# A change to a kernel

A Trainium2 kernel in Tile. Each change is traced through the code before it is run; then its result is given, and at the end why.

## The inputs

The reference program's inputs, by name, type and shape:

~~~text
x: float32 [16, 128, 256]
ctx_512: float32 [16, 128, 128]
itok_BxS2xS_0_7: int32 [16, 128, 128]
L0_attn_W_Q: float32 [16, 256, 64]
L0_attn_b_Q: float32 [16, 64]
L0_attn_W_K: float32 [16, 256, 64]
L0_attn_b_K: float32 [16, 64]
L0_attn_W_V: float32 [16, 256, 64]
L0_attn_b_V: float32 [16, 64]
L0_attn_W_O: float32 [16, 64, 256]
L0_attn_b_O: float32 [256]
L0_xattn_proj_in: float32 [8, 512, 256]
L0_xattn_proj_out: float32 [8, 256, 512]
L0_ffn_router_w: float32 [256, 16]
L0_ffn_wg_r: float32 [16, 256, 64]
L0_ffn_wu_r: float32 [16, 256, 64]
L0_ffn_wd_r: float32 [16, 64, 256]
L0_ffn_wg_s: float32 [2, 256, 128]
L0_ffn_wu_s: float32 [2, 256, 128]
L0_ffn_wd_s: float32 [2, 128, 256]
L1_attn_Wqkv: float32 [256, 768]
L1_attn_Wproj: float32 [256, 256]
L1_attn_bproj: float32 [256]
L1_xattn_Wq: float32 [256, 256]
L1_xattn_bq: float32 [256]
L1_xattn_Wk: float32 [128, 256]
L1_xattn_bk: float32 [256]
L1_xattn_Wv: float32 [128, 256]
L1_xattn_bv: float32 [256]
L1_xattn_Wo: float32 [256, 256]
L1_xattn_bo: float32 [256]
L1_ffn_gate_w: float32 [8, 256]
L1_ffn_gate_b: float32 [8]
L1_ffn_rms_w: float32 [8]
L1_ffn_w1: float32 [8, 256, 512]
L1_ffn_b1: float32 [8, 512]
L1_ffn_w2: float32 [8, 512, 256]
L1_ffn_b2: float32 [8, 256]
~~~

## The kernel

This version passes the check below. Lines that stand in the diff are not repeated here, as marked.

~~~python
from contextlib import ExitStack
import concourse.bass as bass
import concourse.tile as tile
from concourse import mybir
from concourse.masks import make_identity
from concourse._compat import with_exitstack
F32 = mybir.dt.float32
I32 = mybir.dt.int32
AF = mybir.ActivationFunctionType
ALU = mybir.AluOpType
AX = mybir.AxisListType
P = 128
D = 256
KC = D // P
NB = 16
GB = 4
NG = NB // GB
T = GB * P
NH = 16
LAG = 2
EPS = 1e-5
EPS_RMS = 2.0 ** -23
@with_exitstack
def kernel_body(ctx: ExitStack, tc: tile.TileContext, a: dict, out: bass.AP):
    nc = tc.nc
    cp = ctx.enter_context(tc.tile_pool(name="const", bufs=1))
    wp = ctx.enter_context(tc.tile_pool(name="weights", bufs=3))
# ... lines 28 to 33 stand in the diff
        return ps.tile([P, T], F32, tag=tag, name=f"ps{tag}")
    def load_x(g):
        x = xp.tile([P, GB, D], F32, tag="x", name="x")
        nc.sync.dma_start(
            out=x, in_=a["x"][g * GB:(g + 1) * GB].rearrange("b p d -> p b d")
        )
        return x
    def load_w(pool, name, *parts):
        w = pool.tile([P, 2048], F32, tag=pool.name, name=name)
        views, at = [], 0
        for part in parts:
            p_, r, c = part.shape
            v = w[:, at:at + r * c].rearrange("p (r c) -> p r c", r=r)
            nc.sync.dma_start(out=v, in_=part)
            views.append(v)
            at += r * c
        return views if len(views) > 1 else views[0]
    first = ExitStack()
    f1 = first.enter_context(tc.tile_pool(name="first1", bufs=4))
    f3 = first.enter_context(tc.tile_pool(name="first3", bufs=1))
    fz = first.enter_context(tc.tile_pool(name="firstz", bufs=4))
    f2 = first.enter_context(tc.tile_pool(name="first2", bufs=2))
    xs = [load_x(0)]
    wq0 = load_w(f1, "wq0", a["L0_attn_W_Q"])
    wk0 = load_w(f1, "wk0", a["L0_attn_W_K"])
    wv0 = load_w(f1, "wv0", a["L0_attn_W_V"])
    xs += [load_x(g) for g in range(1, NG)]
    wo0 = load_w(f1, "wo0", a["L0_attn_W_O"])
    def load_expert0(e):
        return load_w(wp, f"we0_{e}", a["L0_xattn_proj_in"][e], a["L0_xattn_proj_out"][e])
    def load_expert1(e):
        return load_w(wp, f"we1_{e}", a["L1_ffn_w1"][e], a["L1_ffn_w2"][e])
    ident = cp.tile([P, P], F32, tag="ident", name="ident")
    make_identity(nc, ident)
    ones = cp.tile([P, P], F32, tag="ones", name="ones")
    nc.gpsimd.memset(ones, 1.0)
    mhalf = cp.tile([P, GB], F32, tag="mhalf", name="mhalf")
    nc.gpsimd.memset(mhalf, -0.5)
    def keep_where(t, pattern, base, mult, fill):
        nc.gpsimd.affine_select(
            out=t, in_=t, pattern=pattern, compare_op=ALU.is_ge,
            fill=fill, base=base, channel_multiplier=mult,
        )
    def masks(name, fill, width):
        got = []
        for kind, kept, other in (("m", 1.0, 0.0), ("a", 0.0, fill)):
            t = cp.tile([P, P], F32, tag=name + kind, name=name + kind)
            nc.gpsimd.memset(t, kept)
            if width is None:
                keep_where(t, [[-1, P]], 0, 1, other)
            else:
                keep_where(t, [[-1, P]], width, 1, other)
                keep_where(t, [[1, P]], width, -1, other)
            got.append(t)
        return got
    causal = masks("causal", -100000.0, None)
    band = masks("band", -1000000000.0, 8)
    half = cp.tile([P, 2], F32, tag="half", name="half")
    nc.gpsimd.memset(half, 1.0)
    keep_where(half, [[-64, 2]], 0, 1, 0.0)
    keep_where(half, [[64, 2]], 63, -1, 0.0)
    hm = cp.tile([P, 8], F32, tag="hm", name="hm")
    nc.gpsimd.memset(hm, 1.0)
    keep_where(hm, [[-16, 8]], 0, 1, 0.0)
    keep_where(hm, [[16, 8]], 15, -1, 0.0)
    order = cp.tile([P, GB, 16], F32, tag="order", name="order")
    nc.gpsimd.iota(
        order, pattern=[[0, GB], [1, 16]], base=-16, channel_multiplier=0,
        allow_small_or_imprecise_dtypes=True,
    )
    def const(name, shape, src, pool=None):
        t = (pool or cp).tile(shape, F32, tag=name, name=name)
        nc.gpsimd.dma_start(out=t, in_=src)
        return t
    def row(name, pool=None):
        n = a[name].shape[1]
        return const("r_" + name, [1, n], a[name], pool)
    def spread(name, pool=None):
        n = a[name].shape[1]
        return const("b_" + name, [P, n], a[name].to_broadcast([P, n]), pool)
    bq0 = const("bq0", [P, 8], a["L0_attn_b_Q"])
    bk0 = const("bk0", [P, 8], a["L0_attn_b_K"])
    bk0h = cp.tile([P, 2, 8], F32, tag="bk0h", name="bk0h")
    for h in range(2):
        nc.vector.tensor_scalar(bk0h[:, h, :], bk0, half[:, h:h + 1], None, ALU.mult)
    bv0 = spread("L0_attn_b_V", f3)
    bo0 = row("L0_attn_b_O", f3)
    ctxs = cp.tile([P, NB, P], F32, tag="ctx", name="ctx")
    nc.gpsimd.dma_start(out=ctxs, in_=a["ctx_512"].rearrange("b k s -> k b s"))
    rw = const("rw", [P, KC, 16], a["L0_ffn_router_w"])
    bp1 = row("L1_attn_bproj")
    bq1 = const("bq1", [P, KC], a["L1_xattn_bq"])
    bk1 = const("bk1", [P, KC], a["L1_xattn_bk"])
    bv1 = spread("L1_xattn_bv")
    bo1 = row("L1_xattn_bo")
    gw = const("gw", [P, KC, 8], a["L1_ffn_gate_w"])
    gb = row("L1_ffn_gate_b")
    rms = spread("L1_ffn_rms_w")
    b1 = const("b1", [P, 32], a["L1_ffn_b1"])
    b2 = const("b2", [8, D], a["L1_ffn_b2"])
# ... lines 134 to 140 stand in the diff
                )
            if c == 0:
                nc.vector.tensor_copy(xT[:, c, :], pt)
            else:
                nc.scalar.copy(xT[:, c, :], pt)
# ... lines 146 to 154 stand in the diff
            else:
                nc.vector.scalar_tensor_tensor(
                    out=r, in0=y, scalar=scale, in1=x[:, b, :],
                    op0=ALU.mult, op1=ALU.add,
                )
            st = sp.tile([P, 6], F32, tag="st", name="st")
            nc.vector.bn_stats(st, r)
            nc.vector.bn_aggr(self.mv[:, b, :], st)
        def done(self):
            ve = sp.tile([P, GB], F32, tag="ve", name="ve")
            nc.vector.tensor_scalar(ve, self.mv[:, :, 1], EPS, None, ALU.add)
            rstd = sp.tile([P, GB], F32, tag="rstd", name="rstd")
            nc.gpsimd.tensor_tensor(rstd, ve, mhalf, ALU.pow)
            for b in range(GB):
                nc.vector.tensor_scalar(
                    self.r[:, b, :], self.r[:, b, :],
                    self.mv[:, b, 0:1], rstd[:, b:b + 1], ALU.subtract, ALU.mult,
                )
            return self.r
    def project(pt, w, cols, xT):
        for c in range(KC):
            nc.tensor.matmul(
                pt, lhsT=w[:, c, cols], rhs=xT[:, c, :], start=c == 0, stop=c == KC - 1
            )
    def softmax(s, mask):
        if mask is not None:
            sm = p3.tile([P, 4, P], F32, tag="s", name="sm")
            wide = [m.unsqueeze(1).to_broadcast([P, 4, P]) for m in mask]
            nc.vector.tensor_tensor(sm, s, wide[0], ALU.mult)
            nc.gpsimd.tensor_tensor(sm, sm, wide[1], ALU.add)
            s = sm
        nmax = sp.tile([P, 4], F32, tag="nmax", name="nmax")
        nc.vector.tensor_reduce(nmax, s, AX.X, ALU.max, negate=True)
        e = p3.tile([P, 4, P], F32, tag="p", name="e")
        total = sp.tile([P, 4], F32, tag="total", name="total")
        for h in range(4):
            nc.scalar.activation(
                e[:, h, :], s[:, h, :], AF.Exp, bias=nmax[:, h:h + 1],
                accum_out=total[:, h:h + 1],
            )
# ... lines 195 to 201 stand in the diff
            nc.tensor.transpose(pt[:, h, :], e[:, h, :], ident)
# ... lines 203 to 209 stand in the diff
        nc.vector.tensor_tensor(
# ... lines 211 to 231 stand in the diff
        def project_quad(j):
            qT = p2.tile([P, 2, T], F32, tag="qT", name="qT")
            kT = f2.tile([P, 2, 2, T], F32, tag="kT", name="kT")
            v = p2.tile([P, GB, D], F32, tag="v", name="v")
# ... lines 236 to 256 stand in the diff
                            pv[:, i, :], lhsT=xT[:, c, (b + i) * P:(b + i + 1) * P],
                            rhs=wv0[:, c, cols], start=c == 0, stop=c == KC - 1,
                        )
                nc.vector.tensor_tensor(
# ... lines 261 to 271 stand in the diff
            for i in range(2):
                nc.tensor.matmul(
# ... lines 274 to 289 stand in the diff
                        po, lhsT=zT[c // 2][:, c % 2, b * P:(b + 1) * P], rhs=wo0[:, c, :],
# ... lines 291 to 297 stand in the diff
        zs = {}
        blocks = {}
        def scores(u):
# ... lines 301 to 307 stand in the diff
                )
                blocks[b, j // 2] = kb
            kb = blocks[b, j // 2]
            s = bank("S")
            nc.tensor.matmul(
                s, lhsT=qT[:, j // 2, at],
# ... lines 314 to 342 stand in the diff
            else:
# ... lines 344 to 361 stand in the diff
                        pv[:, i, :], lhsT=xT[:, c, (b + i) * P:(b + i + 1) * P],
# ... lines 363 to 387 stand in the diff
                    start=True, stop=True,
                )
# ... lines 390 to 403 stand in the diff
                got = nc.tensor.matmul(
                    acc[b], lhsT=held[:, b * P:(b + 1) * P], rhs=down(i),
                    start=i == 0 and start is None and b % 2 == 0, stop=i == n - 1,
                    skip_group_check=True,
                )
# ... lines 409 to 417 stand in the diff
        cx = ctxs[:, g * GB:(g + 1) * GB, :].rearrange("p b s -> p (b s)")
# ... lines 419 to 432 stand in the diff
            e, c = divmod(i, 4)
            if c == 0:
                w_exp0[e] = load_expert0(e)
            if i == 0:
                gates[0] = gate(0)
            if c == 1 and e < 7:
                gates[e + 1] = gate(e + 1)
            ph = bank("H")
            project(ph, w_exp0[e][0], slice(c * P, (c + 1) * P), xT)
            hT = p3.tile([P, T], F32, tag="hT", name="hT")
            nc.vector.scalar_tensor_tensor(
# ... lines 444 to 450 stand in the diff
        return norm.done()
    def small(tag, n=16):
        return p2.tile([P, GB, n], F32, tag=tag, name=tag)
    def narrow(tag):
# ... lines 455 to 468 stand in the diff
                    pl[:, b, :], lhsT=xT[:, c, b * P:(b + 1) * P], rhs=rw[:, c, :],
                    start=c == 0, stop=c == KC - 1,
                )
        nm = narrow("r_nm")
        nc.vector.tensor_reduce(nm, pl, AX.X, ALU.max, negate=True)
        pr = small("r_p")
        nc.vector.tensor_tensor(pr, pl, wide(nm, 16), ALU.add)
        nc.scalar.activation(pr, pr, AF.Exp)
        tot = narrow("r_t")
        nc.vector.tensor_reduce(tot, pr, AX.X, ALU.add)
        nc.vector.reciprocal(tot, tot)
        nc.vector.tensor_tensor(pr, pr, wide(tot, 16), ALU.mult)
        def best(p, k):
            m = narrow(f"r_m{k}")
            nc.vector.tensor_reduce(m, p, AX.X, ALU.max)
            at = small(f"r_at{k}")
            nc.vector.tensor_tensor(at, p, wide(m, 16), ALU.is_equal)
            nc.vector.tensor_tensor(at, at, order, ALU.mult)
            first = narrow(f"r_f{k}")
            nc.vector.tensor_reduce(first, at, AX.X, ALU.min)
            one = small(f"r_o{k}")
            nc.vector.tensor_tensor(one, at, wide(first, 16), ALU.is_equal)
            return m, one
        m1, o1 = best(pr, 1)
        rest = small("r_rest")
        nc.vector.scalar_tensor_tensor(
            out=rest, in0=o1, scalar=-2.0, in1=pr, op0=ALU.mult, op1=ALU.add
        )
        m2, o2 = best(rest, 2)
        den = narrow("r_den")
        nc.vector.tensor_tensor(den, m1, m2, ALU.add)
        nc.vector.tensor_scalar(den, den, 1e-9, None, ALU.add)
        nc.vector.reciprocal(den, den)
        for m, o in ((m1, o1), (m2, o2)):
# ... lines 503 to 518 stand in the diff
            cols = slice(j * P, (j + 1) * P)
            pg = bank("H")
# ... lines 521 to 545 stand in the diff
                nc.tensor.matmul(
# ... lines 547 to 552 stand in the diff
        nc.vector.tensor_tensor(sq, lo, lo, ALU.mult)
        ms = narrow("g_ms")
        nc.vector.tensor_reduce(ms, sq, AX.X, ALU.add)
        nc.vector.tensor_scalar(ms, ms, 0.125, EPS_RMS, ALU.mult, ALU.add)
        rs = narrow("g_rs")
        nc.gpsimd.tensor_tensor(rs, ms, mhalf, ALU.pow)
        nc.vector.tensor_tensor(lo, lo, wide(rs, 8), ALU.mult)
        nc.vector.tensor_tensor(
            lo, lo, rms.unsqueeze(1).to_broadcast([P, GB, 8]), ALU.mult
        )
        nm = narrow("g_nm")
# ... lines 564 to 570 stand in the diff
        nc.vector.tensor_scalar(den, g, 1e-6, None, ALU.add)
# ... lines 572 to 579 stand in the diff
            if c == 0:
                w_exp1[e] = load_expert1(e)
            ph = bank("H")
            project(ph, w_exp1[e][0], slice(c * P, (c + 1) * P), xT)
            hT = p3.tile([P, T], F32, tag="hT", name="hT")
            nc.scalar.activation(hT, ph, AF.Gelu, bias=b1[:, i:i + 1])
            return hT
        def biases(acc):
            nc.tensor.matmul(
# ... lines 589 to 642 stand in the diff
    def chunks(w):
        *lead, k, n = w.shape
        w = w.reshape(*lead, k // P, P, n)
        return np.swapaxes(w, -3, -2)
    def heads(w):
        return np.transpose(w, (1, 0, 2)).reshape(w.shape[1], -1)
    o = {k: v[k] for k in ("x", "ctx_512", "itok_BxS2xS_0_7")}
    for k in ("W_Q", "W_K", "W_V"):
        o[f"L0_attn_{k}"] = chunks(heads(v[f"L0_attn_{k}"]))
    o["L0_attn_W_O"] = chunks(v["L0_attn_W_O"].reshape(-1, D))
    for k in ("b_Q", "b_K"):
        o[f"L0_attn_{k}"] = v[f"L0_attn_{k}"].reshape(8, P).T
    o["L0_attn_b_V"] = v["L0_attn_b_V"].reshape(1, -1)
    o["L0_attn_b_O"] = v["L0_attn_b_O"].reshape(1, -1)
    for k in ("proj_in", "proj_out"):
        o[f"L0_xattn_{k}"] = chunks(np.swapaxes(v[f"L0_xattn_{k}"], 1, 2))
    o["L0_ffn_router_w"] = chunks(v["L0_ffn_router_w"])
    for k in ("wg_r", "wu_r", "wg_s", "wu_s"):
        o[f"L0_ffn_{k}"] = chunks(heads(v[f"L0_ffn_{k}"]))
    for k in ("wd_r", "wd_s"):
        o[f"L0_ffn_{k}"] = chunks(v[f"L0_ffn_{k}"].reshape(-1, D))
    o["L1_attn_Wqkv"] = chunks(v["L1_attn_Wqkv"])
    o["L1_attn_Wproj"] = chunks(v["L1_attn_Wproj"])
    o["L1_attn_bproj"] = v["L1_attn_bproj"].reshape(1, -1)
    for k in ("Wq", "Wk", "Wv"):
        o[f"L1_xattn_{k}"] = chunks(v[f"L1_xattn_{k}"])
    o["L1_xattn_Wo"] = chunks(v["L1_xattn_Wo"])
    for k in ("bq", "bk"):
        o[f"L1_xattn_{k}"] = v[f"L1_xattn_{k}"].reshape(KC, P).T
    for k in ("bv", "bo"):
        o[f"L1_xattn_{k}"] = v[f"L1_xattn_{k}"].reshape(1, -1)
    o["L1_ffn_gate_w"] = chunks(v["L1_ffn_gate_w"].T)
    for k in ("gate_b", "rms_w"):
        o[f"L1_ffn_{k}"] = v[f"L1_ffn_{k}"].reshape(1, -1)
    for k in ("w1", "w2"):
        o[f"L1_ffn_{k}"] = chunks(v[f"L1_ffn_{k}"])
    o["L1_ffn_b1"] = v["L1_ffn_b1"].reshape(32, P).T
    o["L1_ffn_b2"] = v["L1_ffn_b2"]
    return {k: np.ascontiguousarray(t) for k, t in o.items()}
def kernel(**inputs):
    import concourse.bacc as _bacc
    from concourse.bass_utils import run_bass_kernel_spmd as _run
    nc = _bacc.Bacc("TRN2", target_bir_lowering=False, num_devices=1)
    arrays, args = {}, {}
    for name, t in _layouts(inputs).items():
        arrays[f"in_{name}"] = t
        args[name] = nc.dram_tensor(
            f"in_{name}", t.shape, mybir.dt.from_np(t.dtype), kind="ExternalInput"
        ).ap()
    out = nc.dram_tensor("out_0", (NB, P, D), F32, kind="ExternalOutput").ap()
    with tile.TileContext(nc) as tc:
        kernel_body(tc, args, out)
    r = _run(nc, [arrays], core_ids=[0])
    return r.results[0]["out_0"]
~~~

## The check

Each version is built for the chip and then run in the instruction-level simulator with its race detector on. The run must end, and the outputs must be finite and agree with the reference within bounds. A version can fail by a data race, a semaphore race, a deadlock, NaN or inf, wrong values, a read of memory that it has not written, or a refusal by the build. The simulator fills memory that was never written with NaN and refuses most reads of bytes that still belong to an earlier tile. Tile gives a tile its slot at its first write; tiles of one tag take their slots in the order in which the code first writes them, while other ready work may be reordered; a deadlock over slots is found when the kernel is built. The race detector takes semaphore waits and drains, with what follows from them, as order. Queue order serves between TensorE's matmuls and transposes, except in the row-tile case below; on another engine it does not order a compute instruction's write after an earlier compute instruction's read, whatever the distance. It also counts as data races, when nothing orders them, two engines on one PSUM bank and 32-partition quadrant, reads included; two matmuls from different row tiles of one tiling mode into one bank and quadrant; and two Pool instructions in which different Q7 cores both read or both write the same 16 partitions, the cores being counted from each operand's start partition. A wait on an engine's compute instruction covers its earlier compute instructions. Most reads of SBUF or PSUM bytes last written under another tensor's name are refused, padding included.

## Change 1, to the kernel above

~~~diff
--- before.py
+++ after.py
@@ -28,6 +28,7 @@
     xp = ctx.enter_context(tc.tile_pool(name="acts", bufs=5))
     p2 = ctx.enter_context(tc.tile_pool(name="p2", bufs=2))
     p3 = ctx.enter_context(tc.tile_pool(name="p3", bufs=3))
+    dp = ctx.enter_context(tc.tile_pool(name="dram", bufs=2, space=bass.MemoryType.DRAM))
     sp = ctx.enter_context(tc.tile_pool(name="small", bufs=4))
     ps = ctx.enter_context(tc.tile_pool(name="psum", bufs=2, space=bass.MemoryType.PSUM))
     def bank(tag):
@@ -134,7 +135,7 @@
     def transposed(x):
         xT = xp.tile([P, KC, T], F32, tag="xT", name="xT")
         for c in range(KC):
-            pt = bank("O")
+            pt = bank("H")
             for b in range(GB):
                 nc.tensor.transpose(
                     pt[:, b * P:(b + 1) * P], x[:, b, c * P:(c + 1) * P], ident
@@ -146,9 +147,11 @@
         return xT
     class Norm:
         def __init__(self):
-            self.r = xp.tile([P, GB, D], F32, tag="x", name="xn")
+            self.r = None
             self.mv = sp.tile([P, GB, 2], F32, tag="mv", name="mv")
         def add(self, b, x, y, scale=None):
+            if self.r is None:
+                self.r = xp.tile([P, GB, D], F32, tag="x", name="xn")
             r = self.r[:, b, :]
             if scale is None:
                 nc.vector.tensor_tensor(r, y, x[:, b, :], ALU.add)
@@ -195,7 +198,7 @@
         inv = sp.tile([P, 4], F32, tag="inv", name="inv")
         nc.vector.reciprocal(inv, total)
         return e, inv
-    def attend(z, e, inv, v):
+    def attend(z, e, inv, v, tag="O"):
         width = z.shape[2]
         pt = bank("O").rearrange("p (h q) -> p h q", h=4)
         for h in range(4):
@@ -203,7 +206,7 @@
         eT = p3.tile([P, 4, P], F32, tag="pt", name="eT")
         nc.scalar.copy(eT, pt)
         n = 4 * width
-        pz = bank("O")[:, :n]
+        pz = bank(tag)[:, :n]
         for h in range(4):
             cols = slice(h * width, (h + 1) * width)
             nc.tensor.matmul(pz[:, cols], lhsT=eT[:, h, :], rhs=v[:, cols], start=True, stop=True)
@@ -211,21 +214,55 @@
             z, pz.rearrange("p (h e) -> p h e", h=4),
             inv.unsqueeze(2).to_broadcast([P, 4, width]), ALU.mult,
         )
-    def turned(zT, z):
-        pt = bank("O")[:, :D].rearrange("p (c q) -> p c q", c=2)
+    def turned(zT, z, tag="O"):
+        pt = bank(tag)[:, :D].rearrange("p (c q) -> p c q", c=2)
         for c in range(2):
             nc.tensor.transpose(pt[:, c, :], z[:, c * P:(c + 1) * P], ident)
         nc.scalar.copy(zT, pt)
+    GAP = "gap"
+    class Stream:
+        def __init__(self, gen, us):
+            self.gen, self.us, self.done, self.at, self.can = gen, us, 0.0, 0.0, None
+    class Weaver:
+        def __init__(self):
+            self.now = 0.0
+            self.short = []
+        def piece(self, t):
+            t.can = None
+            try:
+                got = next(t.gen)
+            except StopIteration:
+                return False
+            if callable(got):
+                t.can = got
+            elif isinstance(got, tuple):
+                t.at = self.now + got[1]
+            else:
+                self.now += got
+                t.done += got
+            return True
+        def weave(self, *streams):
+            live = list(streams)
+            while live:
+                free = [t for t in self.short + live if t.can is None or t.can()]
+                assert free, "nothing can go on"
+                ready = [t for t in free if t.at <= self.now]
+                if ready:
+                    t = min(ready, key=lambda t: (t in live, t.done / t.us))
+                else:
+                    t = min(free, key=lambda t: t.at)
+                if not self.piece(t):
+                    (live if t in live else self.short).remove(t)
     def pipelined(first, second, units):
         ahead = []
         for u in units:
-            ahead.append((u, first(u)))
+            ahead.append((u, (yield from first(u))))
             if len(ahead) > LAG:
                 u0, got = ahead.pop(0)
-                second(u0, got)
+                yield from second(u0, got)
         for u0, got in ahead:
-            second(u0, got)
-    def attention0(x, xT):
+            yield from second(u0, got)
+    def attention0(x, xT, tag):
         norm = Norm()
         qkv = {}
         zT = [None] * 4
@@ -236,21 +273,22 @@
             for i in range(2):
                 c = 2 * j + i
                 cols = slice(c * P, (c + 1) * P)
-                pq = bank("O")
+                pq = bank("H")
                 project(pq, wq0, cols, xT)
                 nc.vector.tensor_scalar(
                     qT[:, i, :], pq, bq0[:, c:c + 1], 0.125, ALU.add, ALU.mult
                 )
-                pk = bank("O")
+                pk = bank("H")
                 project(pk, wk0, cols, xT)
                 for h in range(2):
                     nc.scalar.activation(
                         kT[:, i, h, :], pk, AF.Identity,
                         bias=bk0h[:, h, c:c + 1], scale=half[:, h:h + 1],
                     )
+                yield 3.44
             cols = slice(j * D, (j + 1) * D)
             for b in range(0, GB, 2):
-                pv = bank("O").rearrange("p (b f) -> p b f", b=2)
+                pv = bank("H").rearrange("p (b f) -> p b f", b=2)
                 for i in range(2):
                     for c in range(KC):
                         nc.tensor.matmul(
@@ -261,11 +299,12 @@
                     v[:, b:b + 2, :], pv,
                     bv0[:, cols].unsqueeze(1).to_broadcast([P, 2, D]), ALU.add,
                 )
+                yield 1.72
             qkv[j] = qT, kT, v
         def scores(u):
             j, b = u
             if b == 0:
-                project_quad(j)
+                yield from project_quad(j)
             qT, kT, _ = qkv[j]
             s = bank("S").rearrange("p (h k) -> p h k", h=4)
             at = slice(b * P, (b + 1) * P)
@@ -274,16 +313,19 @@
                     s[:, 2 * i:2 * i + 2, :], lhsT=qT[:, i, at], rhs=kT[:, i, :, at],
                     start=True, stop=True,
                 )
-            return softmax(s, causal)
+            got = softmax(s, causal)
+            yield 0.86
+            return got
         def values(u, got):
             j, b = u
             z = p2.tile([P, D], F32, tag="z", name="z")
-            attend(z.rearrange("p (h e) -> p h e", h=4), *got, qkv[j][2][:, b, :])
+            attend(z.rearrange("p (h e) -> p h e", h=4), *got, qkv[j][2][:, b, :], tag)
             if b == 0:
                 zT[j] = fz.tile([P, 2, T], F32, tag="zT", name="zT")
-            turned(zT[j][:, :, b * P:(b + 1) * P], z)
+            turned(zT[j][:, :, b * P:(b + 1) * P], z, tag)
+            yield 1.6
             if j == 3:
-                po = bank("O")[:, :D]
+                po = bank("H")[:, :D]
                 nc.tensor.matmul(po, lhsT=ones[0:1, :], rhs=bo0, start=True, stop=False)
                 for c in range(8):
                     nc.tensor.matmul(
@@ -291,7 +333,8 @@
                         start=False, stop=c == 7,
                     )
                 norm.add(b, x, po)
-        pipelined(scores, values, [(j, b) for j in range(4) for b in range(GB)])
+                yield 3.9
+        yield from pipelined(scores, values, [(j, b) for j in range(4) for b in range(GB)])
         return norm.done()
     def attention16(x, qT, kT, v, wo, bo, mask):
         norm = Norm()
@@ -301,7 +344,7 @@
             b, j = u
             at = slice(b * P, (b + 1) * P)
             if j % 2 == 0:
-                kb = later["p3"].tile([P, 8, P], F32, tag="kb", name="kb")
+                kb = later["kb"].tile([P, 8, P], F32, tag="kb", name="kb")
                 nc.gpsimd.tensor_tensor(
                     kb, kT[:, j // 2, at].unsqueeze(1).to_broadcast([P, 8, P]),
                     hm.unsqueeze(2).to_broadcast([P, 8, P]), ALU.mult,
@@ -314,29 +357,33 @@
                 rhs=kb[:, (j % 2) * 4:(j % 2) * 4 + 4, :].rearrange("p h k -> p (h k)"),
                 start=True, stop=True,
             )
-            return softmax(s.rearrange("p (h k) -> p h k", h=4), mask)
+            got = softmax(s.rearrange("p (h k) -> p h k", h=4), mask)
+            yield 0.86
+            return got
         def values(u, got):
             b, j = u
             if j == 0:
                 zs[b] = p2.tile([P, D], F32, tag="z", name="z")
             cols = slice(j * 64, (j + 1) * 64)
             attend(zs[b][:, cols].rearrange("p (h e) -> p h e", h=4), *got, v[:, b, cols])
+            yield 1.4
             if j == 3:
                 zT = p3.tile([P, 2, P], F32, tag="pt", name="zT16")
                 turned(zT, zs[b])
-                po = bank("O")[:, :D]
+                po = bank("H")[:, :D]
                 nc.tensor.matmul(po, lhsT=ones[0:1, :], rhs=bo, start=True, stop=False)
                 for c in range(KC):
                     nc.tensor.matmul(
                         po, lhsT=zT[:, c, :], rhs=wo[:, c, :], start=False, stop=c == KC - 1
                     )
                 norm.add(b, x, po)
-        pipelined(scores, values, [(b, j) for b in range(GB) for j in range(4)])
+                yield 1.6
+        yield from pipelined(scores, values, [(b, j) for b in range(GB) for j in range(4)])
         return norm.done()
     def queries16(xT, w, bias):
         qT = p2.tile([P, KC, T], F32, tag="qT", name="qT")
         for c in range(KC):
-            pq = bank("O")
+            pq = bank("H")
             project(pq, w, slice(c * P, (c + 1) * P), xT)
             if bias is None:
                 nc.vector.tensor_scalar(qT[:, c, :], pq, 0.25, None, ALU.mult)
@@ -344,18 +391,20 @@
                 nc.vector.tensor_scalar(
                     qT[:, c, :], pq, bias[:, c:c + 1], 0.25, ALU.add, ALU.mult
                 )
+            yield 1.72
         return qT
     def attention1(x, xT):
         wqkv, wo = w_attn1
-        qT = queries16(xT, wqkv, None)
+        qT = yield from queries16(xT, wqkv, None)
         kT = later["p2"].tile([P, KC, T], F32, tag="kT16", name="kT")
         for c in range(KC):
-            pk = bank("O")
+            pk = bank("H")
             project(pk, wqkv, slice(D + c * P, D + (c + 1) * P), xT)
             nc.scalar.copy(kT[:, c, :], pk)
+            yield 1.72
         v = p2.tile([P, GB, D], F32, tag="v", name="v")
         for b in range(0, GB, 2):
-            pv = bank("O").rearrange("p (b f) -> p b f", b=2)
+            pv = bank("H").rearrange("p (b f) -> p b f", b=2)
             for i in range(2):
                 for c in range(KC):
                     nc.tensor.matmul(
@@ -363,25 +412,27 @@
                         rhs=wqkv[:, c, 2 * D:3 * D], start=c == 0, stop=c == KC - 1,
                     )
             nc.scalar.copy(v[:, b:b + 2, :], pv)
-        return attention16(x, qT, kT, v, wo, bp1, band)
+            yield 1.72
+        return (yield from attention16(x, qT, kT, v, wo, bp1, band))
     def cross1(x, xT, g):
         wq, wk, wv, wo = w_cross1
-        qT = queries16(xT, wq, bq1)
-        pc = bank("O")
+        qT = yield from queries16(xT, wq, bq1)
+        pc = bank("H")
         for b in range(GB):
             nc.tensor.transpose(pc[:, b * P:(b + 1) * P], ctxs[:, g * GB + b, :], ident)
         cT = p3.tile([P, T], F32, tag="s", name="cT")
         nc.vector.tensor_copy(cT, pc)
         kT = later["p2"].tile([P, KC, T], F32, tag="kT16", name="kT")
         for c in range(KC):
-            pk = bank("O")
+            pk = bank("H")
             nc.tensor.matmul(
                 pk, lhsT=wk[:, 0, c * P:(c + 1) * P], rhs=cT, start=True, stop=True
             )
             nc.scalar.activation(kT[:, c, :], pk, AF.Identity, bias=bk1[:, c:c + 1])
+            yield 0.86
         v = p2.tile([P, GB, D], F32, tag="v", name="v")
         for b in range(0, GB, 2):
-            pv = bank("O").rearrange("p (b f) -> p b f", b=2)
+            pv = bank("H").rearrange("p (b f) -> p b f", b=2)
             for i in range(2):
                 nc.tensor.matmul(
                     pv[:, i, :], lhsT=cT[:, (b + i) * P:(b + i + 1) * P], rhs=wv[:, 0, :],
@@ -390,14 +441,16 @@
             nc.vector.tensor_tensor(
                 v[:, b:b + 2, :], pv, bv1.unsqueeze(1).to_broadcast([P, 2, D]), ALU.add
             )
-        return attention16(x, qT, kT, v, wo, bo1, None)
-    def accumulate(hidden, down, n, start=None):
+            yield 0.86
+        return (yield from attention16(x, qT, kT, v, wo, bo1, None))
+    def accumulate(hidden, down, n, us, start=None):
         sums = [bank("M").rearrange("p (b d) -> p b d", b=2) for _ in range(2)]
         acc = [sums[b // 2][:, b % 2, :] for b in range(GB)]
         if start is not None:
             for t in sums:
                 start(t)
         held = hidden(0)
+        yield 1.72
         for i in range(n):
             ahead = hidden(i + 1) if i + 1 < n else None
             for b in range(GB):
@@ -409,9 +462,10 @@
                 if i == 0 and start is None:
                     tc.keep_in_program_order(got)
             held = ahead
+            yield us
         return acc
     def ensemble0(x, xT, g):
-        it = f3.tile([P, GB, P], I32, tag="it", name="it")
+        it = p2.tile([P, GB, P], I32, tag="it", name="it", bufs=1)
         nc.sync.dma_start(
             out=it, in_=a["itok_BxS2xS_0_7"][g * GB:(g + 1) * GB].rearrange("b k s -> k b s")
         )
@@ -419,14 +473,14 @@
         gates = {}
         w_exp0 = {}
         def gate(e):
-            chose = f2.tile([P, T], F32, tag="chose", name="chose")
+            chose = p2.tile([P, T], F32, tag="cw", name="chose")
             nc.vector.scalar_tensor_tensor(
                 out=chose, in0=it.rearrange("p b s -> p (b s)"), scalar=float(e), in1=cx,
                 op0=ALU.is_equal, op1=ALU.mult,
             )
             pg = bank("H")
             nc.tensor.matmul(pg, lhsT=ones, rhs=chose, start=True, stop=True)
-            gt = f2.tile([P, T], F32, tag="gt", name="gt")
+            gt = p2.tile([P, T], F32, tag="sg", name="gt")
             nc.scalar.copy(gt, pg)
             return gt
         def hidden(i):
@@ -444,7 +498,7 @@
                 out=hT, in0=ph, scalar=0.0, in1=gates[e], op0=ALU.max, op1=ALU.mult
             )
             return hT
-        acc = accumulate(hidden, lambda i: w_exp0[i // 4][1][:, i % 4, :], 32)
+        acc = yield from accumulate(hidden, lambda i: w_exp0[i // 4][1][:, i % 4, :], 32, 3.65)
         norm = Norm()
         for b in range(GB):
             norm.add(b, x, acc[b])
@@ -455,14 +509,8 @@
         return p2.tile([P, GB], F32, tag=tag, name=tag)
     def wide(t, n):
         return t.unsqueeze(2).to_broadcast([P, GB, n])
-    def spreader():
-        sel = later["p1"].tile([16, 1024], F32, tag="sel", name="sel")
-        nc.gpsimd.memset(sel, 1.0)
-        keep_where(sel, [[1, 1024]], 0, -64, 0.0)
-        keep_where(sel, [[-1, 1024]], 63, 64, 0.0)
-        return sel
     def route(xT):
-        pl = bank("O")[:, :GB * 16].rearrange("p (b e) -> p b e", b=GB)
+        pl = bank("H")[:, :GB * 16].rearrange("p (b e) -> p b e", b=GB)
         for b in range(GB):
             for c in range(KC):
                 nc.tensor.matmul(
@@ -503,16 +551,20 @@
             nc.vector.tensor_tensor(m, m, den, ALU.mult)
             nc.vector.tensor_tensor(o, o, wide(m, 16), ALU.mult)
         nc.vector.tensor_tensor(o1, o1, o2, ALU.add)
-        pt = bank("O")[0:16, :]
+        yield 0.9
+        yield GAP, 9.0
+        pt = bank("H")[0:16, :]
         for b in range(GB):
             nc.tensor.transpose(pt[:, b * P:(b + 1) * P], o1[:, b, :], ident)
-        comb = later["p1"].tile([16, T], F32, tag="comb", name="comb")
+        comb = p3.tile([16, T], F32, tag="hT", name="comb")
         nc.vector.tensor_copy(comb, pt)
-        return comb
-    def experts0(x, xT):
+        held = dp.tile([16, T], F32, tag="comb", name="combd", bufs=4)
+        nc.sync.dma_start(out=held, in_=comb)
+        yield 0.5
+        return held
+    def experts0(x, xT, comb):
         wgr, wur, wdr = w_ffn0
         wgs, wus, wds = w_shared0
-        comb = route(xT)
         def hidden(i):
             shared = i < 2
             j = i if shared else i - 2
@@ -521,25 +573,31 @@
             project(pg, wgs if shared else wgr, cols, xT)
             pu = bank("H")
             project(pu, wus if shared else wur, cols, xT)
-            sg = later["p2"].tile([P, T], F32, tag="sg", name="sg")
+            sg = p2.tile([P, T], F32, tag="sg", name="sg")
             nc.scalar.activation(sg, pg, AF.Silu)
             hT = p3.tile([P, T], F32, tag="hT", name="hT")
             if shared:
                 nc.vector.tensor_tensor(hT, sg, pu, ALU.mult)
             else:
-                pc = bank("H")
-                nc.tensor.matmul(pc, lhsT=sel[:, cols], rhs=comb, start=True, stop=True)
-                gu = later["p1"].tile([P, T], F32, tag="gu", name="gu")
-                nc.vector.tensor_tensor(gu, sg, pu, ALU.mult)
-                nc.vector.tensor_tensor(hT, gu, pc, ALU.mult)
+                cw = p2.tile([P, T], F32, tag="cw", name="cw")
+                for k in range(2):
+                    e = 2 * j + k
+                    nc.sync.dma_start(
+                        out=cw[k * 64:(k + 1) * 64, :],
+                        in_=comb[e:e + 1, :].to_broadcast([64, T]),
+                    )
+                nc.vector.tensor_tensor(sg, sg, pu, ALU.mult)
+                nc.gpsimd.tensor_tensor(hT, sg, cw, ALU.mult)
             return hT
-        acc = accumulate(hidden, lambda i: wds[:, i, :] if i < 2 else wdr[:, i - 2, :], 10)
+        acc = yield from accumulate(
+            hidden, lambda i: wds[:, i, :] if i < 2 else wdr[:, i - 2, :], 10, 5.16
+        )
         norm = Norm()
         for b in range(GB):
             norm.add(b, x, acc[b])
         return norm.done()
     def gate1(xT):
-        pl = bank("O")[:, :GB * 8].rearrange("p (b e) -> p b e", b=GB)
+        pl = bank("H")[:, :GB * 8].rearrange("p (b e) -> p b e", b=GB)
         for b in range(GB):
             nc.tensor.matmul(pl[:, b, :], lhsT=ones[0:1, :], rhs=gb, start=True, stop=False)
             for c in range(KC):
@@ -547,6 +605,7 @@
                     pl[:, b, :], lhsT=xT[:, c, b * P:(b + 1) * P], rhs=gw[:, c, :],
                     start=False, stop=c == KC - 1,
                 )
+        yield 0.9
         lo = small("g_l", 8)
         nc.vector.tensor_copy(lo, pl)
         sq = small("g_s", 8)
@@ -564,7 +623,7 @@
         nc.vector.tensor_reduce(nm, lo, AX.X, ALU.max, negate=True)
         nc.vector.tensor_tensor(lo, lo, wide(nm, 8), ALU.add)
         nc.scalar.activation(lo, lo, AF.Exp, scale=2.0)
-        g = narrow("g_g")
+        g = p2.tile([P, GB], F32, tag="g_g", name="g_g", bufs=4)
         nc.vector.tensor_reduce(g, lo, AX.X, ALU.add)
         nc.vector.reciprocal(g, g)
         den = narrow("g_d")
@@ -572,8 +631,7 @@
         nc.vector.reciprocal(den, den)
         nc.vector.tensor_tensor(g, g, den, ALU.mult)
         return g
-    def experts1(x, xT):
-        ng = gate1(xT)
+    def experts1(x, xT, ng):
         w_exp1 = {}
         def hidden(i):
             e, c = divmod(i, 4)
@@ -589,54 +647,84 @@
                 acc, lhsT=ones[0:8, :], rhs=b2.unsqueeze(1).to_broadcast([8, 2, D]),
                 start=True, stop=False, skip_group_check=True,
             )
-        acc = accumulate(hidden, lambda i: w_exp1[i // 4][1][:, i % 4, :], 32, biases)
+        acc = yield from accumulate(
+            hidden, lambda i: w_exp1[i // 4][1][:, i % 4, :], 32, 3.44, biases
+        )
         norm = Norm()
         for b in range(GB):
             norm.add(b, x, acc[b], ng[:, b:b + 1])
         return norm.done()
+    later = {}
+    weaver = Weaver()
     xTs = [transposed(x) for x in xs]
-    later = {}
-    def run(layer, g, last=False):
-        y = layer(xs[g], xTs[g], g)
-        if last:
+    written = [0] * NG
+    extra = [None] * NG
+    def tail(number, g, y):
+        yield GAP, 6.0
+        xs[g], xTs[g] = y, transposed(y)
+        yield 0.9
+        if number in (1, 4):
+            yield GAP, 1.5
+            extra[g] = yield from (route if number == 1 else gate1)(xTs[g])
+        written[g] += 1
+    def run(number, g):
+        yield lambda: written[g] == number
+        x, xT = xs[g], xTs[g]
+        if number == 0:
+            y = yield from attention0(x, xT, "M" if g == 0 else "O")
+        elif number == 1:
+            y = yield from ensemble0(x, xT, g)
+        elif number == 2:
+            y = yield from experts0(x, xT, extra[g])
+        elif number == 3:
+            y = yield from attention1(x, xT)
+        elif number == 4:
+            y = yield from cross1(x, xT, g)
+        else:
+            y = yield from experts1(x, xT, extra[g])
             nc.sync.dma_start(
                 out=out[g * GB:(g + 1) * GB].rearrange("b p d -> p b d"), in_=y
             )
-        else:
-            xs[g], xTs[g] = y, transposed(y)
-    def a0(x, xT, g):
-        return attention0(x, xT)
-    def f0(x, xT, g):
-        return experts0(x, xT)
-    def a1(x, xT, g):
-        return attention1(x, xT)
-    def e1(x, xT, g):
-        return experts1(x, xT)
-    for g in range(NG):
-        run(a0, g)
-    for g in range(NG):
-        run(ensemble0, g)
+            return
+        weaver.short.append(Stream(tail(number, g, y), 1.0))
+    COST = (95.0, 119.0, 53.0, 57.0, 52.0, 112.0)
+    def side_by_side(attentions, dense):
+        def chain(layers):
+            for layer in layers:
+                yield from run(*layer)
+        sides = [
+            Stream(chain(layers), share * sum(COST[n] for n, _ in layers))
+            for layers, share in ((attentions, 0.85), (dense, 1.0)) if layers
+        ]
+        weaver.weave(*sides)
+    side_by_side([(0, 0)], [])
+    side_by_side([(0, 1)], [(1, 0)])
+    side_by_side([(0, 2)], [(1, 1)])
+    side_by_side([(0, 3)], [(1, 2)])
     first.close()
-    f4 = ctx.enter_context(tc.tile_pool(name="later4", bufs=4, reuse_waits="tile"))
-    later["p1"] = ctx.enter_context(tc.tile_pool(name="later1", bufs=1, reuse_waits="tile"))
-    later["p3"] = ctx.enter_context(tc.tile_pool(name="later3", bufs=3, reuse_waits="tile"))
-    later["p2"] = ctx.enter_context(tc.tile_pool(name="later2", bufs=2, reuse_waits="tile"))
+    for name, bufs in (("w4", 4), ("w2", 2), ("p2", 2), ("kb", 2)):
+        later[name] = ctx.enter_context(
+            tc.tile_pool(name="later_" + name, bufs=bufs, reuse_waits="tile")
+        )
     w_ffn0 = [
-        load_w(f4, n, a[f"L0_ffn_{n}"]) for n in ("wg_r", "wu_r", "wd_r")
+        load_w(later["w4"], n, a[f"L0_ffn_{n}"]) for n in ("wg_r", "wu_r", "wd_r")
     ]
-    w_shared0 = load_w(f4, "ws", a["L0_ffn_wg_s"], a["L0_ffn_wu_s"], a["L0_ffn_wd_s"])
-    f5 = ctx.enter_context(tc.tile_pool(name="later5", bufs=2, reuse_waits="tile"))
-    w_attn1 = load_w(f5, "wa1", a["L1_attn_Wqkv"], a["L1_attn_Wproj"])
+    w_shared0 = load_w(
+        later["w4"], "ws", a["L0_ffn_wg_s"], a["L0_ffn_wu_s"], a["L0_ffn_wd_s"]
+    )
+    w_attn1 = load_w(later["w2"], "wa1", a["L1_attn_Wqkv"], a["L1_attn_Wproj"])
     w_cross1 = load_w(
-        f5, "wx1", a["L1_xattn_Wq"], a["L1_xattn_Wk"], a["L1_xattn_Wv"], a["L1_xattn_Wo"]
+        later["w2"], "wx1", a["L1_xattn_Wq"], a["L1_xattn_Wk"], a["L1_xattn_Wv"],
+        a["L1_xattn_Wo"]
     )
-    sel = spreader()
-    order_of = [
-        (f0, 0), (f0, 1), (a1, 0), (f0, 2), (a1, 1), (f0, 3), (cross1, 0), (a1, 2),
-        (cross1, 1), (e1, 0), (a1, 3), (cross1, 2), (e1, 1), (cross1, 3), (e1, 2), (e1, 3),
-    ]
-    for layer, g in order_of:
-        run(layer, g, layer is e1)
+    side_by_side([], [(1, 3), (2, 0)])
+    side_by_side([(3, 0)], [(2, 1)])
+    side_by_side([(3, 1)], [(2, 2)])
+    side_by_side([(4, 0)], [(2, 3)])
+    side_by_side([(3, 2), (4, 1)], [(5, 0)])
+    side_by_side([(3, 3), (4, 2)], [(5, 1)])
+    side_by_side([(4, 3)], [(5, 2)])
+    side_by_side([], [(5, 3)])
 def _layouts(inputs):
     import numpy as np
     v = {k: np.asarray(t) for k, t in inputs.items()}
~~~

### Trace

1. Hunks in order.
- New DRAM pool `dp`. `transposed` moves from PSUM tag O to H.
- `Norm.r` (tag `x`, pool `acts`, `bufs=5`) is now taken at the first `add`.
- `attend` and `turned` gain `tag`. `Stream` and `Weaver` are new, and `pipelined` becomes a generator.
- attention0: projections and `po` move to H, z work uses O or M, and yields are added.
- attention16, queries16, attention1, cross1: H banks, `kb` in a 2-slot pool, yields.
- `accumulate` yields. `it`, `chose` and `gt` move to `p2` (tags `it`, `cw`, `sg`).
- `spreader` is removed. `route` writes `combd` in DRAM, and `experts0` reads it back by broadcast DMA into `cw`.
- `gate1` runs early, with `g_g` at 4 slots.
- The driver weaves two chains, with `tail` doing the transposes.

2. PSUM space: tags S, O, H and M with two banks each make 8 banks, all that exist. With `tag="M"` for g=0 no dense layer is woven in, so M is free. Nothing grows.

3. SBUF looks near the limit, so it is added in bytes for the first phase.
- `const`: 16288 (ctx 8192, masks 2048, ident and ones 1024, rows and spreads 4096, b2 1024 less bo0 and bv0, small ones 32 to 256).
- `weights` 3x8192=24576. `acts` 10x4096=40960.
- `p2`: 2x(4096+4096+1024+2048+2048)=26624, `it` 2048, router and gate tiles about 4416, total 33088.
- `p3` 12x2048=24576. `small` about 896.
- first1 32768, first3 5120, firstz 16384, first2 16384.
- The sum is 211040 against about 212,800, so it fits by about 1,800. The later pools need 32768+16384+8192+8192=65536 against 70656 freed.

4. Is the new DRAM path legal? `nc.sync.dma_start(out=held, in_=comb)` is SBUF to DRAM, and the `cw` loads go back to partitions 0-63 and 64-127. No DMA touches PSUM. The final multiply `nc.gpsimd.tensor_tensor(hT, sg, cw, ALU.mult)` has SBUF operands only, as GpSimd requires. Expert rows are e=2j+k; j runs 0 to 7, so e runs 0 to 15, inside 16. `combd` is written whole before it is read, and DRAM tile dependencies are tracked.

5. `hT` in `experts0` and `comb` share tag `hT`: comb is [16, T] F32, 2048 bytes per partition, the size of the slot. The `sel` matmul went with its constant; no reader of `sel` is printed.

6. Slots of tag `x`. Initially xs[0..3] hold 4 of 5. attention0 g=0 takes the fifth, and its adds release the old xs[0]. Entering `side_by_side([(0, 1)], [(1, 0)])`, live are y0, x1, x2, x3: 4. Two layers now run at once, each needing its own `Norm.r`. Can both exist together? That would be six tiles in five slots; it depends on the weave order.

7. Totals of the weave. attention0 yields 4x(2x3.44+2x1.72)=41.28, 16x0.86=13.76, 16x1.6=25.6, 4x3.9=15.6: 96.24 in all, against us=0.85x95=80.75. ensemble0 yields 1.72+32x3.65=118.52 against us=119. Ratios at the end are 1.192 and 0.996, so the ensemble ends first. It starts once `written[0] == 1`, after attention has done 6.88, then catches up because its ratio is the lower.

8. Near the end. Before `values` of unit (3,0), attention has 41.28+15x0.86+12x1.6=73.38; after its 1.6 it has 74.98 (0.9285). The ensemble after 30 trips stands at 111.22 (0.9346), so attention goes next: it emits `po` for b=0 and `norm.add`, and the x-tag tile `xn` of g=1 takes slot five. Attention stands at 78.88 (0.9768). The ensemble then goes to 114.87 (0.9653) and 118.52 (0.99597). Attention does scores of (3,3), 79.74 (0.9875), and values of (3,1), 81.34 (1.0073). Now the ensemble is lower and emits its four `norm.add` calls.

9. That `xn` is the sixth live x tile. y0 is read by these same adds (`x[:, b, :]`). x2 and x3 await later layers. The attention's own `xn` is its output. Only x1 can go, and its last reader is attention's add for b=3, which is not yet emitted. By itself this is no deadlock: other ready work may be reordered, and attention's adds need no new x tile. The `st` tiles of attention's later adds queue behind the ensemble's, yet the additions reading x1 do not need them.

10. Does something later in the code tie add b=3 to the blocked tile? `tail(1, 0, y)` starts with `yield GAP, 6.0`, so `at = N+6`. Attention then emits po/add b=1 (N+3.9), values (3,2) (N+5.5), which is still below 6, then po/add b=2 (N+9.4). The tail is now ready, and `key=lambda t: (t in live, ...)` prefers the short stream: `transposed(y)` writes two `bank("H")` tiles. A piece later the 1.5 gap opens. Values (3,3) brings now to N+0.9+9.4+1.6=N+11.9, past N+11.8, so `route` emits another `bank("H")`. Only then does attention emit `po = bank("H")[:, :D]` for b=3.

11. H tiles are first written in code order. The two transposes read y, the ensemble's normalised result, so they cannot be written before the ensemble's `xn` has a slot. The `po` of b=3 stands behind them and behind `pl`. The circle is: ensemble `xn` waits for x1's slot; x1 waits for add b=3; that add waits for `po`; `po` waits for the H tiles of `transposed(y)`; those wait for ensemble `xn`. Reordering cannot break it, since each link is data, a slot, or the first-write order within one tag. The moved tag (O to H in both places) and the lazy `xn` do not break it either.

12. Remaining places. Does `weave` itself assert? `free` always holds attention or a tail here. `cw` and `sg` are shared between ensemble and experts0 with two slots; the first gate is read before the third is written, since `gates[e+1]` is produced at c=1 and the old gate ends at c=3 of e. `held` is `hidden(i+1)` ahead: at most two experts' weights are live of three. `kb` at 2 slots: with LAG 2 it is read in `scores` only, by a matmul, so it is safe. Group flags in M: in the g=0 attention no accumulation is open there; later groups use O.

13. Weighing: space fits narrowly and no race or illegal operand was found. The slot circle of steps 8 to 11 is fixed by the program text and does not depend on timing on the chip, so the build should meet it in the second weave. The forecast is a deadlock over slots; the remaining doubt is about omitted lines and about the yield arithmetic.

Verdict before the run: it deadlocks (chance of passing: 14 in 100).

### Result

The version deadlocked.

~~~text
DeadlockException: Deadlock detected!
Tile it_3449 (needed by I-3450, InstDMACopy from kernel.py::469) is waiting for a slot of tag 'it' (without tag= or offset=, a tile's tag is its name) of pool 'p2' (bufs=1); all of that tag's slots are held by it_2231.
Tile chose_2322 (needed by I-2323, InstTensorScalarPtr from kernel.py::477) is waiting for a slot of tag 'cw' of pool 'p2' (bufs=2); all of that tag's slots are held by chose_2238, chose_2249.
Tile xn_2016 (needed by I-2017, InstTensorTensor from kernel.py::157) is waiting for a slot of tag 'x' of pool 'acts' (bufs=5); all of that tag's slots are held by x_100, x_102, x_98, xn_1963, xn_853.
Tile we0_3_2552 (needed by I-2553, InstDMACopy from kernel.py::48) is waiting for a slot of tag 'weights' of pool 'weights' (bufs=3); all of that tag's slots are held by we0_0_2235, we0_1_2288, we0_2_2452.
If the tiles on a line above must be live at the same time, raise bufs= for their tag or give some of them another tag.
  line 781, in kernel: with tile.TileContext(nc) as tc:
~~~

## Trying a fix

Steps 8 to 11 found it: xn_2016 is the ensemble's sixth `x` tile, and x_98, x_100, x_102, xn_853 and xn_1963 fill `bufs=5`. A sixth slot is needed; `xT`, with one live tile per group, can give up its fifth, equally large slot.

~~~diff
--- before.py
+++ after.py
@@ -26,5 +26,5 @@
     cp = ctx.enter_context(tc.tile_pool(name="const", bufs=1))
     wp = ctx.enter_context(tc.tile_pool(name="weights", bufs=3))
-    xp = ctx.enter_context(tc.tile_pool(name="acts", bufs=5))
+    xp = ctx.enter_context(tc.tile_pool(name="acts", bufs=6))
     p2 = ctx.enter_context(tc.tile_pool(name="p2", bufs=2))
     p3 = ctx.enter_context(tc.tile_pool(name="p3", bufs=3))
@@ -134,5 +134,5 @@
     b2 = const("b2", [8, D], a["L1_ffn_b2"])
     def transposed(x):
-        xT = xp.tile([P, KC, T], F32, tag="xT", name="xT")
+        xT = xp.tile([P, KC, T], F32, tag="xT", name="xT", bufs=4)
         for c in range(KC):
             pt = bank("H")
~~~

Four group tiles and one `xn` for each of two woven layers make six. `acts` stays at 40960 bytes, since both tags take 4096 per slot. A new `xT` is first written in the tail, after the old one's last reader in code order, so four slots serve. The `it`, `cw` and `weights` lines should clear as followers. The remaining risk is a race that the deadlock hid, or a tile held across a yield in a left-out line. Chance of passing: 85 in 100.

The patched version passed the check.

The run confirms that six `x` and four `xT` slots pass; the two lines were not tested apart, and the patched version was not run on a chip. The patch cures the fault and leaves the weave as it was. It gives up the spare `xT` slot, so a group's new `xT` has no fifth slot to start in while all four are in use. Giving attention0's `po` another PSUM tag is a second place to mend, untested.

## Why change 1 failed

The rule that decides is the check's own: tiles of one tag are first written in code order. A wait for a slot can therefore end only if the slot's release does not need the waiting tile, whether through data, through a slot, or by standing in some tag behind a tile that itself needs the waiting one. Before the change each layer was emitted whole before the next, so four group tiles and one output filled the five slots, and every read of the old tile preceded the next request.

On a chip. The build stops while the instructions are being ordered, so no program exists and nothing reaches a chip.

The trace in hindsight. Steps 8 to 11 decided it, and the message agrees. Recounted, the weave numbers hold: 73.38, 78.88, 118.52, and N+11.9 against N+11.8.

One small slip: step 3 lists "rows and spreads 4096" beside "b2 1024". The four kilobyte-sized tiles are `bp1`, `bo1`, `bv1` and `b2`, so the 4096 already holds `b2`. The listed parts would pass the total of 16288, which is nevertheless right, and the sum 211040 stands. With about 1,800 bytes spare, a sixth `x` slot of 4096 needs room from elsewhere, and the fifth `xT` slot gives exactly that.

The message names the sixth `x` tile and the five holders that steps 8 and 9 forecast, which answers most of the doubt of step 13. It does not name the tag H: that link of the circle rests on the code and on the recount of the yields. The passing run of the patched version shows no further fault behind the deadlock, which agrees with the outcome of step 12's checks of `kb`, weights and gates, though none was run as a separate question.

To carry over. When generators interleave two layers, count the live tiles of each shared tag at the worst crossing, then follow the emission order of every other shared tag (here the PSUM tag H): a release that stands behind a tile depending on the blocked one closes a circle.
